# Start-up reordered: four weight pieces alongside the first normalisation, the other pieces after it, and a triangular first-layer product order on the tensor engine

A Trainium2 kernel in raw Bass, reviewed for correctness before it was run.

## The reference

~~~python
import numpy as np
import jax
import jax.numpy as jnp
def _softmax(x, axis=-1):
    return jax.nn.softmax(x, axis=axis)
def _gelu(x):
    return jax.nn.gelu(x, approximate=True)
def _silu(x):
    return jax.nn.silu(x)
def _sigmoid(x):
    return jax.nn.sigmoid(x)
def _layernorm(x, axis=-1, eps=1e-5):
    m = jnp.mean(x, axis=axis, keepdims=True)
    v = jnp.var(x, axis=axis, keepdims=True)
    return (x - m) / jnp.sqrt(v + eps)
def _scatter_add(tgt, idx, src, axis=0):
    return tgt.at[idx].add(src)
def _segment_sum(src, seg, n):
    return jax.ops.segment_sum(src, seg, n)
kernel_name = 'mk_conv_preact_d4_conv_nhwc1024_ceb4d6'
def setup_inputs(seed: int = 0):
    np.random.seed(seed)
    _w = jnp.asarray
    def _rec_inputs():
        import jax
        import jax.numpy as jnp
        _gk = jax.random.key(seed)
        x = 7.22e-05 + 1 * jax.random.normal(jax.random.fold_in(_gk, 1), (64, 16, 8, 1024), jnp.float32)
        return x
    x = _rec_inputs()
    def _L0_conv_setup():
        import jax, jax.numpy as jnp
        import numpy as np
        B, C, N, D = (64, 16, 8, 1024)
        key = jax.random.key(seed)
        k1, k2, k3 = jax.random.split(key, 3)
        coeffs = jax.random.normal(k1, (B, C, N, D), dtype=jnp.float32)
        bound = 1.0 / np.sqrt(D)
        W = jax.random.uniform(k2, (D, D), dtype=jnp.float32, minval=-bound, maxval=bound)
        b = jax.random.uniform(k3, (D,), dtype=jnp.float32, minval=-bound, maxval=bound)
        threshold = jnp.float32(0.1)
        return {'coeffs': coeffs, 'W': W, 'b': b, 'threshold': threshold}
    _L0_conv_all = _L0_conv_setup()
    _L0_conv_in = {k: v for k, v in _L0_conv_all.items() if k in ('W', 'b', 'threshold', )}
    del _L0_conv_all
    def _L1_conv_setup():
        import jax, jax.numpy as jnp
        import numpy as np
        B, C, N, D = (64, 16, 8, 1024)
        key = jax.random.key(seed)
        k1, k2, k3 = jax.random.split(key, 3)
        coeffs = jax.random.normal(k1, (B, C, N, D), dtype=jnp.float32)
        bound = 1.0 / np.sqrt(D)
        W = jax.random.uniform(k2, (D, D), dtype=jnp.float32, minval=-bound, maxval=bound)
        b = jax.random.uniform(k3, (D,), dtype=jnp.float32, minval=-bound, maxval=bound)
        threshold = jnp.float32(0.1)
        return {'coeffs': coeffs, 'W': W, 'b': b, 'threshold': threshold}
    _L1_conv_all = _L1_conv_setup()
    _L1_conv_in = {k: v for k, v in _L1_conv_all.items() if k in ('W', 'b', 'threshold', )}
    del _L1_conv_all
    def _L2_conv_setup():
        import jax, jax.numpy as jnp
        import numpy as np
        B, C, N, D = (64, 16, 8, 1024)
        key = jax.random.key(seed)
        k1, k2, k3 = jax.random.split(key, 3)
        coeffs = jax.random.normal(k1, (B, C, N, D), dtype=jnp.float32)
        bound = 1.0 / np.sqrt(D)
        W = jax.random.uniform(k2, (D, D), dtype=jnp.float32, minval=-bound, maxval=bound)
        b = jax.random.uniform(k3, (D,), dtype=jnp.float32, minval=-bound, maxval=bound)
        threshold = jnp.float32(0.1)
        return {'coeffs': coeffs, 'W': W, 'b': b, 'threshold': threshold}
    _L2_conv_all = _L2_conv_setup()
    _L2_conv_in = {k: v for k, v in _L2_conv_all.items() if k in ('W', 'b', 'threshold', )}
    del _L2_conv_all
    def _L3_conv_setup():
        import jax, jax.numpy as jnp
        import numpy as np
        B, C, N, D = (64, 16, 8, 1024)
        key = jax.random.key(seed)
        k1, k2, k3 = jax.random.split(key, 3)
        coeffs = jax.random.normal(k1, (B, C, N, D), dtype=jnp.float32)
        bound = 1.0 / np.sqrt(D)
        W = jax.random.uniform(k2, (D, D), dtype=jnp.float32, minval=-bound, maxval=bound)
        b = jax.random.uniform(k3, (D,), dtype=jnp.float32, minval=-bound, maxval=bound)
        threshold = jnp.float32(0.1)
        return {'coeffs': coeffs, 'W': W, 'b': b, 'threshold': threshold}
    _L3_conv_all = _L3_conv_setup()
    _L3_conv_in = {k: v for k, v in _L3_conv_all.items() if k in ('W', 'b', 'threshold', )}
    del _L3_conv_all
    return {
        "x": x,
        "L0_conv_W": _L0_conv_in["W"],
        "L0_conv_b": _L0_conv_in["b"],
        "L0_conv_threshold": _L0_conv_in["threshold"],
        "L1_conv_W": _L1_conv_in["W"],
        "L1_conv_b": _L1_conv_in["b"],
        "L1_conv_threshold": _L1_conv_in["threshold"],
        "L2_conv_W": _L2_conv_in["W"],
        "L2_conv_b": _L2_conv_in["b"],
        "L2_conv_threshold": _L2_conv_in["threshold"],
        "L3_conv_W": _L3_conv_in["W"],
        "L3_conv_b": _L3_conv_in["b"],
        "L3_conv_threshold": _L3_conv_in["threshold"],
    }
def reference(x, L0_conv_W, L0_conv_b, L0_conv_threshold, L1_conv_W, L1_conv_b, L1_conv_threshold, L2_conv_W, L2_conv_b, L2_conv_threshold, L3_conv_W, L3_conv_b, L3_conv_threshold):
    import jax
    import jax.numpy as jnp
    def _L0_conv_ref(coeffs, W, b, threshold):
        import jax, jax.numpy as jnp
        import numpy as np
        B, C, N, D = (64, 16, 8, 1024)
        gate = jax.nn.sigmoid(jnp.einsum('bcnd,ed->bcne', coeffs, W) + b)
        gated = coeffs * gate
        return jnp.where(jnp.abs(gated) < threshold, jnp.float32(0.0), gated)
    def _L1_conv_ref(coeffs, W, b, threshold):
        import jax, jax.numpy as jnp
        import numpy as np
        B, C, N, D = (64, 16, 8, 1024)
        gate = jax.nn.sigmoid(jnp.einsum('bcnd,ed->bcne', coeffs, W) + b)
        gated = coeffs * gate
        return jnp.where(jnp.abs(gated) < threshold, jnp.float32(0.0), gated)
    def _L2_conv_ref(coeffs, W, b, threshold):
        import jax, jax.numpy as jnp
        import numpy as np
        B, C, N, D = (64, 16, 8, 1024)
        gate = jax.nn.sigmoid(jnp.einsum('bcnd,ed->bcne', coeffs, W) + b)
        gated = coeffs * gate
        return jnp.where(jnp.abs(gated) < threshold, jnp.float32(0.0), gated)
    def _L3_conv_ref(coeffs, W, b, threshold):
        import jax, jax.numpy as jnp
        import numpy as np
        B, C, N, D = (64, 16, 8, 1024)
        gate = jax.nn.sigmoid(jnp.einsum('bcnd,ed->bcne', coeffs, W) + b)
        gated = coeffs * gate
        return jnp.where(jnp.abs(gated) < threshold, jnp.float32(0.0), gated)
    def _gn(v, G=32, eps=1e-5):
        B_, H_, W_, C_ = v.shape
        g = v.reshape(B_, H_, W_, G, C_ // G)
        m = jnp.mean(g, axis=(1, 2, 4), keepdims=True)
        s = jnp.var(g, axis=(1, 2, 4), keepdims=True)
        return ((g - m) / jnp.sqrt(s + eps)).reshape(v.shape)
    def _ln_c(v, eps=1e-6):
        m = jnp.mean(v, axis=-1, keepdims=True)
        s = jnp.var(v, axis=-1, keepdims=True)
        return (v - m) / jnp.sqrt(s + eps)
    def _ln_t(v, eps=1e-5):
        m = jnp.mean(v, axis=-1, keepdims=True)
        s = jnp.var(v, axis=-1, keepdims=True)
        return (v - m) / jnp.sqrt(s + eps)
    def _to_tokens(v):
        B_, H_, W_, C_ = v.shape
        return v.reshape(B_, H_ * W_, C_)
    def _from_tokens(t, like):
        return t.reshape(like.shape)
    x = x + _L0_conv_ref(_gn(x), L0_conv_W, L0_conv_b, L0_conv_threshold)
    x = x + _L1_conv_ref(_gn(x), L1_conv_W, L1_conv_b, L1_conv_threshold)
    x = x + _L2_conv_ref(_gn(x), L2_conv_W, L2_conv_b, L2_conv_threshold)
    x = x + _L3_conv_ref(_gn(x), L3_conv_W, L3_conv_b, L3_conv_threshold)
    return x
_drawn_inputs = setup_inputs
def setup_inputs(seed=0):
    import zlib
    import numpy as np
    out = dict(_drawn_inputs(seed))
    spreads = {}
    factors = {'L0_conv_b': 8.0, 'L1_conv_b': 26.46, 'L2_conv_b': 33.386, 'L3_conv_b': 40.787}
    for name, (base, spread) in spreads.items():
        noise = np.random.default_rng([zlib.crc32(name.encode()), seed]).standard_normal(out[name].shape)
        drawn = base * np.exp(spread * noise) if base else spread * noise
        out[name] = jnp.asarray(drawn.astype(out[name].dtype))
    for name, factor in factors.items():
        out[name] = (out[name] * factor).astype(out[name].dtype)
    return out
~~~

## The kernel before

This version passed the check below.

~~~python
from contextlib import ExitStack
import concourse.bass as bass
from concourse import mybir
P = 128
F32 = mybir.dt.float32
F16 = mybir.dt.float16
U32 = mybir.dt.uint32
ALU = mybir.AluOpType
ACT = mybir.ActivationFunctionType
LAYERS = 4
SAMPLES = 4
N_IN_SAMPLE = 128
ROWS = SAMPLES * N_IN_SAMPLE
EPS = 1e-5
X_SCALE = 256.0
W_SUM_LIMIT = 16384.0
W_SUM_FLOOR = 1e-30
GROUP = 4
AHEAD = 5
TURN = 32
def build(nc, x_dram, w_dram, b_dram, thr_dram, out_dram):
    blocks, chunks = x_dram.shape[0], x_dram.shape[1]
    tiles = chunks
    steps_per_block = LAYERS * tiles
    pieces = LAYERS * tiles
    piece = chunks * P
    with ExitStack() as ctx:
        def sb(name, shape, dt):
            return ctx.enter_context(nc.sbuf_tensor(name, shape, dt))
        def sem(name):
            return ctx.enter_context(nc.semaphore(name))
        w_hi = sb("w_hi", [P, LAYERS, tiles, piece], F16)
        w_lo = sb("w_lo", [P, LAYERS, tiles, piece], F16)
        resid = sb("resid", [P, chunks, ROWS], F32)
        normed = sb("normed", [P, chunks, ROWS], F32)
        n_hi = sb("n_hi", [P, 2, chunks, ROWS], F16)
        n_lo = sb("n_lo", [P, 2, chunks, ROWS], F16)
        gated = sb("gated", [P, 2, ROWS], F32)
        stage = sb("stage", [P, 4, ROWS], F32)
        stats = sb("stats", [P, 3, TURN], F32)
        stats_turned = sb("stats_turned", [P, 3, TURN], F32)
        group_stats = sb("group_stats", [P, 2, 2], F32)
        coef_turned = sb("coef_turned", [P, 2, 2], F32)
        coef = sb("coef", [P, 2, 2, TURN], F32)
        minus_half = sb("minus_half", [P, 1], F32)
        eps = sb("eps", [P, 1], F32)
        bias = sb("bias", [P, LAYERS, tiles], F32)
        threshold = sb("threshold", [P, LAYERS], F32)
        w_sum = sb("w_sum", [P, LAYERS, tiles], F32)
        w_max = sb("w_max", [P, LAYERS, tiles], F32)
        w_inv = sb("w_inv", [P, LAYERS, tiles], F32)
        w_scale = sb("w_scale", [P, LAYERS, tiles], F32)
        w_unscale = sb("w_unscale", [P, LAYERS, tiles], F32)
        z_scale = sb("z_scale", [P, LAYERS, tiles], F32)
        banks = ctx.enter_context(nc.psum_tensor("banks", [P, tiles, ROWS], F32))
        products = sem("products")
        gates = sem("gates")
        gated_ready = sem("gated_ready")
        magnitudes = sem("magnitudes")
        kept = sem("kept")
        summed = sem("summed")
        stats_ready = sem("stats_ready")
        turned = sem("turned")
        aggregated = sem("aggregated")
        inv_std = sem("inv_std")
        coef_ready = sem("coef_ready")
        spread = sem("spread")
        normed_ready = sem("normed_ready")
        hi_ready = sem("hi_ready")
        lo_ready = sem("lo_ready")
        var_eps = sem("var_eps")
        x_loaded = [sem(f"x_loaded{k}") for k in range(chunks)]
        stored = [sem(f"stored{j}") for j in range(4)]
        w_loaded = [sem(f"w_loaded{j}") for j in range(10)]
        w_summed = sem("w_summed")
        w_max_ready = sem("w_max_ready")
        w_limited = sem("w_limited")
        w_inverted = sem("w_inverted")
        w_scaled = sem("w_scaled")
        w_hi_ready = sem("w_hi_ready")
        w_ready = sem("w_ready")
        w_unscaled = sem("w_unscaled")
        z_scales = sem("z_scales")
        constants = sem("constants")
        params = sem("params")
        landings = [part[:, LAYERS - 1, 2 * j:2 * j + 2, :].rearrange("p a n -> p (a n)").bitcast(F32)
                    for j in range(tiles // 2) for part in (w_hi, w_lo)]
        landings += [stage[:, 2 * j:2 * j + 2, :].rearrange("p a n -> p (a n)") for j in range(2)]
        last_landings = [4, 5, 6, 8, 9, 7, 8, 9]
        def landing(q):
            layer, e = divmod(q, tiles)
            return last_landings[e] if layer == LAYERS - 1 else q % len(landings)
        def before(q):
            return max((r for r in range(q) if landing(r) == landing(q)), default=None)
        def loads_until(q):
            return 16 * sum(landing(r) == landing(q) for r in range(q + 1))
        def stage_piece(q):
            return landings[landing(q)]
        def lag(layer):
            return 2 if layer == LAYERS - 1 else 1
        def of_sample(ap, s):
            return ap.rearrange("p (h r q) -> p h r q", h=2, q=2)[:, s // 2, :, s % 2]
        def first_tile(blk, layer):
            return blk * steps_per_block + layer * tiles
        block = ctx.enter_context(nc.Block())
        @block.sync
        def _(sp):
            def load_x(blk, k):
                sp.dma_start(resid[:, k, :], x_dram[blk, k]).then_inc(x_loaded[k], 16)
            def load_w(q):
                if before(q) is not None:
                    sp.wait_ge(w_ready, before(q) + 1)
                sp.dma_start(stage_piece(q), w_dram[q // tiles, q % tiles]).then_inc(w_loaded[landing(q)], 16)
            def turn_over(blk, more):
                for k in range(chunks):
                    sp.wait_ge(summed, first_tile(blk, LAYERS - 1) + k + 1)
                    if more:
                        load_x(blk + 1, k)
                    sp.dma_start(out_dram[blk, k], stage[:, k % 4, :]).then_inc(stored[k % 4], 16)
            for k in range(chunks):
                load_x(0, k)
                load_w(k)
                if k == GROUP:
                    sp.dma_start(bias[:], b_dram).then_inc(params, 16)
                    sp.dma_start(threshold[:], thr_dram).then_inc(params, 16)
            for q in range(tiles, pieces):
                load_w(q)
            turn_over(0, True)
            with sp.Fori(1, blocks - 1) as blk:
                turn_over(blk, True)
            turn_over(blocks - 1, False)
            for j in range(4):
                sp.wait_ge(stored[j], 16 * blocks * chunks // 4)
        @block.tensor
        def _(pe):
            def wait_w(layer, e, first):
                if first:
                    pe.wait_ge(w_ready, layer * tiles + e + 1)
            def add_chunk(layer, e, k):
                for w, n in ((w_hi, n_hi), (w_hi, n_lo), (w_lo, n_hi)):
                    last = nc.tensor.matmul(
                        banks[:, e, :], w[:, layer, e, k * P:(k + 1) * P], n[:, layer % 2, k, :],
                        start=(k == 0 and w is w_hi and n is n_hi), stop=(k == chunks - 1 and w is w_lo))
                if k == chunks - 1:
                    last.then_inc(products, 1)
            def layer_products(blk, layer, first):
                base = first_tile(blk, layer)
                for k in range(chunks):
                    pe.wait_ge(lo_ready, base + k + 1)
                    for e in range(GROUP):
                        if k == 0:
                            wait_w(layer, e, first)
                            if not (first and layer == 0):
                                pe.wait_ge(kept, base - tiles + e + 1)
                        add_chunk(layer, e, k)
                for e in range(GROUP, tiles):
                    wait_w(layer, e, first)
                    if not (first and layer == 0):
                        pe.wait_ge(kept, base - tiles + e + 1)
                    for k in range(chunks):
                        add_chunk(layer, e, k)
            for layer in range(LAYERS):
                layer_products(0, layer, True)
            with pe.Fori(1, blocks) as blk:
                for layer in range(LAYERS):
                    layer_products(blk, layer, False)
        @block.scalar
        def _(act):
            def sum_piece(q):
                layer, e = divmod(q, tiles)
                act.wait_ge(w_loaded[landing(q)], loads_until(q))
                nc.scalar.activation(w_hi[:, layer, e, :], stage_piece(q), ACT.Abs,
                                     accum_out=w_sum[:, layer, e:e + 1]).then_inc(w_summed, 1)
            def gate(blk, layer, e):
                t = first_tile(blk, layer) + e
                act.wait_ge(products, t + 1)
                nc.scalar.activation(banks[:, e, :], banks[:, e, :], ACT.Sigmoid,
                                     bias=bias[:, layer, e:e + 1],
                                     scale=z_scale[:, layer, e:e + 1]).then_inc(gates, 1)
            def magnitude(blk, layer, e):
                t = first_tile(blk, layer) + e
                act.wait_ge(gated_ready, t + 1)
                nc.scalar.activation(banks[:, e, :], gated[:, e % 2, :], ACT.Abs).then_inc(magnitudes, 1)
            def normalise(n, k):
                act.wait_ge(spread, n + 1)
                for s in range(SAMPLES):
                    last = nc.scalar.activation(
                        of_sample(normed[:, k, :], s), of_sample(resid[:, k, :], s), ACT.Identity,
                        scale=coef[:, k % 2, 0, s:s + 1], bias=coef[:, k % 2, 1, s:s + 1])
                last.then_inc(normed_ready, 1)
            def high_part(n, k, half):
                act.wait_ge(normed_ready, n + 1)
                nc.scalar.activation(n_hi[:, half, k, :], normed[:, k, :], ACT.Copy,
                                     scale=X_SCALE).then_inc(hi_ready, 1)
            def finish(blk, layer, first=False, more=True):
                to_norm = first_tile(blk, layer) + tiles
                piece0 = (layer + 1) * tiles + AHEAD
                if first:
                    act.wait_ge(z_scales, layer + 1)
                for s in range(tiles + lag(layer) + 1):
                    k = s - lag(layer) - 1
                    if s < tiles:
                        gate(blk, layer, s)
                    if k >= 0 and more:
                        normalise(to_norm + k, k)
                    if s < tiles:
                        magnitude(blk, layer, s)
                    if k >= 0 and more:
                        high_part(to_norm + k, k, (layer + 1) % 2)
                    if first and s < tiles and piece0 + s < pieces:
                        sum_piece(piece0 + s)
            for k in range(chunks):
                if k == 0:
                    sum_piece(0)
                sum_piece(k + 1)
                normalise(k, k)
                high_part(k, k, 0)
            for q in range(chunks + 1, chunks + AHEAD):
                sum_piece(q)
            act.wait_ge(params, 32)
            for layer in range(LAYERS):
                finish(0, layer, first=True)
            with act.Fori(1, blocks - 1) as blk:
                for layer in range(LAYERS):
                    finish(blk, layer)
            for layer in range(LAYERS):
                finish(blocks - 1, layer, more=layer < LAYERS - 1)
        @block.vector
        def _(dve):
            def gating(blk, layer, e):
                t = first_tile(blk, layer) + e
                dve.wait_ge(gates, t + 1)
                nc.vector.tensor_tensor(gated[:, e % 2, :], normed[:, e, :], banks[:, e, :],
                                        ALU.mult).then_inc(gated_ready, 1)
            def keep(blk, layer, e):
                t = first_tile(blk, layer) + e
                dve.wait_ge(magnitudes, t + 1)
                nc.vector.scalar_tensor_tensor(
                    out=gated[:, e % 2, :], in0=banks[:, e, :], scalar=threshold[:, layer:layer + 1],
                    in1=gated[:, e % 2, :], op0=ALU.is_ge, op1=ALU.mult).then_inc(kept, 1)
            def statistics(n, k):
                for h in range(2):
                    half = resid[:, k, h * 2 * N_IN_SAMPLE:(h + 1) * 2 * N_IN_SAMPLE]
                    last = nc.vector.bn_stats(
                        stats[:, :, 2 * h:2 * h + 2].rearrange("p v s -> p s v"), half)
                last.then_inc(stats_ready, 1)
                dve.wait_ge(stats_ready, n + 1)
                nc.vector.transpose(stats_turned[:].rearrange("p v c -> p (v c)"),
                                    stats[:].rearrange("p v c -> p (v c)")).then_inc(turned, 1)
                dve.wait_ge(constants, 3)
                dve.wait_ge(turned, n + 1)
                nc.vector.bn_aggr(group_stats[:, k % 2, :],
                                  stats_turned[:].rearrange("p v c -> p c v")).then_inc(aggregated, 1)
            def spread_coef(n, k):
                dve.wait_ge(coef_ready, n + 1)
                nc.vector.transpose(coef[:, k % 2, :, :],
                                    coef_turned[:, k % 2, :].unsqueeze(2).to_broadcast([P, 2, TURN]))\
                    .then_inc(spread, 1)
            def low_part(n, k, half):
                dve.wait_ge(hi_ready, n + 1)
                nc.vector.scalar_tensor_tensor(
                    out=n_lo[:, half, k, :], in0=normed[:, k, :], scalar=X_SCALE,
                    in1=n_hi[:, half, k, :], op0=ALU.mult, op1=ALU.subtract).then_inc(lo_ready, 1)
            def scale_piece(q):
                layer, e = divmod(q, tiles)
                col = slice(e, e + 1)
                dve.wait_ge(w_limited, q + 1)
                nc.vector.reciprocal(w_inv[:, layer, col], w_max[:, layer, col]).then_inc(w_inverted, 1)
                dve.wait_ge(w_inverted, q + 1)
                nc.vector.tensor_scalar(w_scale[:, layer, col].bitcast(U32), w_inv[:, layer, col].bitcast(U32),
                                        0x7F800000, None, ALU.bitwise_and).then_inc(w_scaled, 1)
            def low_piece(q):
                layer, e = divmod(q, tiles)
                dve.wait_ge(w_hi_ready, q + 1)
                nc.vector.scalar_tensor_tensor(
                    out=w_lo[:, layer, e, :], in0=stage_piece(q), scalar=w_scale[:, layer, e:e + 1],
                    in1=w_hi[:, layer, e, :], op0=ALU.mult, op1=ALU.subtract).then_inc(w_ready, 1)
            def layer_scales(layer):
                nc.vector.reciprocal(w_unscale[:, layer, :], w_scale[:, layer, :]).then_inc(w_unscaled, 1)
                dve.wait_ge(w_unscaled, layer + 1)
                nc.vector.tensor_scalar(z_scale[:, layer, :], w_unscale[:, layer, :], 1.0 / X_SCALE, None,
                                        ALU.mult).then_inc(z_scales, 1)
            def finish(blk, layer, first=False, more=True):
                last_layer = layer == LAYERS - 1
                to_norm = first_tile(blk, layer) + tiles
                piece0 = (layer + 1) * tiles + AHEAD
                for s in range(tiles + lag(layer) + 1):
                    c, k = s - lag(layer), s - lag(layer) - 1
                    if k >= 0 and more:
                        spread_coef(to_norm + k, k)
                    if 2 <= s < tiles and last_layer:
                        dve.wait_ge(summed, first_tile(blk, layer) + s - 1)
                    if s < tiles:
                        gating(blk, layer, s)
                    if 0 <= c < tiles and more:
                        if last_layer:
                            dve.wait_ge(x_loaded[c], 16 * (blk + 2))
                        else:
                            dve.wait_ge(summed, first_tile(blk, layer) + c + 1)
                        statistics(to_norm + c, c)
                    if s < tiles:
                        keep(blk, layer, s)
                    if first and 1 <= s <= tiles and piece0 + s - 1 < pieces:
                        scale_piece(piece0 + s - 1)
                    if k >= 0 and more:
                        low_part(to_norm + k, k, (layer + 1) % 2)
                    if first and 2 <= s <= tiles + 1 and piece0 + s - 2 < pieces:
                        low_piece(piece0 + s - 2)
                if first and not last_layer:
                    layer_scales(layer + 1)
            nc.vector.memset(minus_half[:], -0.5).then_inc(constants, 1)
            nc.vector.memset(eps[:], EPS).then_inc(constants, 1)
            nc.vector.memset(stats[:], 1.0).then_inc(constants, 1)
            dve.wait_ge(constants, 3)
            for k in range(-1, chunks + 1):
                if k + 1 < chunks:
                    dve.wait_ge(x_loaded[k + 1], 16)
                    statistics(k + 1, k + 1)
                if 0 <= k < chunks:
                    spread_coef(k, k)
                if k > 0:
                    low_part(k - 1, k - 1, 0)
                if 0 <= k < chunks:
                    scale_piece(k)
                if k > 0:
                    low_piece(k - 1)
            layer_scales(0)
            for q in range(chunks, chunks + AHEAD):
                scale_piece(q)
                if q > chunks:
                    low_piece(q - 1)
            low_piece(chunks + AHEAD - 1)
            dve.wait_ge(params, 32)
            for layer in range(LAYERS):
                finish(0, layer, first=True)
            with dve.Fori(1, blocks - 1) as blk:
                for layer in range(LAYERS):
                    finish(blk, layer)
            for layer in range(LAYERS):
                finish(blocks - 1, layer, more=layer < LAYERS - 1)
        @block.gpsimd
        def _(pool):
            def coefficients(n, k):
                ring = k % 2
                mean, var = group_stats[:, ring, 0:1], group_stats[:, ring, 1:2]
                std_inv, shift = coef_turned[:, ring, 0:1], coef_turned[:, ring, 1:2]
                pool.wait_ge(aggregated, n + 1)
                nc.gpsimd.tensor_tensor(var, var, eps[:], ALU.add).then_inc(var_eps, 1)
                pool.wait_ge(var_eps, n + 1)
                nc.gpsimd.tensor_tensor(std_inv, var, minus_half[:], ALU.pow).then_inc(inv_std, 1)
                pool.wait_ge(constants, 3)
                pool.wait_ge(inv_std, n + 1)
                nc.gpsimd.tensor_scalar(shift, mean, std_inv, -1.0, ALU.mult, ALU.mult).then_inc(coef_ready, 1)
            def add(blk, layer, e, first):
                t = first_tile(blk, layer) + e
                pool.wait_ge(kept, t + 1)
                if layer < LAYERS - 1:
                    out = resid[:, e, :]
                else:
                    out = stage[:, e % 4, :]
                    if not first:
                        pool.wait_ge(stored[e % 4], 32 * blk + 16 * (e // 4))
                    elif e >= 4:
                        pool.wait_ge(stored[e % 4], 16)
                nc.gpsimd.tensor_tensor(out, resid[:, e, :], gated[:, e % 2, :], ALU.add).then_inc(summed, 1)
            def limit_piece(q):
                layer, e = divmod(q, tiles)
                col = slice(e, e + 1)
                pool.wait_ge(w_summed, q + 1)
                nc.gpsimd.partition_all_reduce(w_max[:, layer, col], w_sum[:, layer, col], P,
                                               bass.bass_isa.ReduceOp.max).then_inc(w_max_ready, 1)
                pool.wait_ge(w_max_ready, q + 1)
                nc.gpsimd.tensor_scalar(w_max[:, layer, col], w_max[:, layer, col], 1.0 / W_SUM_LIMIT,
                                        W_SUM_FLOOR, ALU.mult, ALU.max).then_inc(w_limited, 1)
            def split_piece(q):
                layer, e = divmod(q, tiles)
                pool.wait_ge(w_scaled, q + 1)
                nc.gpsimd.tensor_scalar(w_hi[:, layer, e, :], stage_piece(q), w_scale[:, layer, e:e + 1], 1.0,
                                        ALU.mult, ALU.mult).then_inc(w_hi_ready, 1)
            def finish(blk, layer, first=False, more=True):
                to_norm = first_tile(blk, layer) + tiles
                piece0 = (layer + 1) * tiles + AHEAD
                for s in range(tiles + lag(layer)):
                    c = s - lag(layer)
                    if first and 1 <= s <= tiles and piece0 + s - 1 < pieces:
                        limit_piece(piece0 + s - 1)
                    if c >= 0 and more:
                        coefficients(to_norm + c, c)
                    if s < tiles:
                        add(blk, layer, s, first)
                    if first and 1 <= s <= tiles and piece0 + s - 1 < pieces:
                        split_piece(piece0 + s - 1)
            pool.wait_ge(constants, 3)
            for k in range(chunks):
                coefficients(k, k)
                limit_piece(k)
                split_piece(k)
            limit_piece(chunks)
            for q in range(chunks, chunks + AHEAD):
                if q + 1 < chunks + AHEAD:
                    limit_piece(q + 1)
                split_piece(q)
            for layer in range(LAYERS):
                finish(0, layer, first=True)
            with pool.Fori(1, blocks - 1) as blk:
                for layer in range(LAYERS):
                    finish(blk, layer)
            for layer in range(LAYERS):
                finish(blocks - 1, layer, more=layer < LAYERS - 1)
def kernel(**inputs):
    import numpy as np
    import concourse.bacc as bacc
    from concourse.bass_utils import run_bass_kernel_spmd
    x = np.asarray(inputs["x"])
    d = x.shape[-1]
    chunks, blocks = d // P, x.shape[0] // SAMPLES
    xt = x.reshape(blocks, 2, 2, N_IN_SAMPLE, chunks, P).transpose(0, 4, 5, 1, 3, 2)
    w = [np.asarray(inputs[f"L{i}_conv_W"]).reshape(chunks, P, chunks, P).transpose(0, 3, 2, 1)
         for i in range(LAYERS)]
    b = [np.asarray(inputs[f"L{i}_conv_b"]).reshape(chunks, P).T for i in range(LAYERS)]
    thr = [np.broadcast_to(np.asarray(inputs[f"L{i}_conv_threshold"]).reshape(1, 1), (P, 1))
           for i in range(LAYERS)]
    arrays = {
        "x_t": np.ascontiguousarray(xt).reshape(blocks, chunks, P, ROWS),
        "w_t": np.ascontiguousarray(np.stack(w)).reshape(LAYERS, chunks, P, chunks * P),
        "b_t": np.ascontiguousarray(np.stack(b, axis=1)),
        "thr_t": np.ascontiguousarray(np.concatenate(thr, axis=1)),
    }
    nc = bacc.Bacc("TRN2", target_bir_lowering=False, num_devices=1)
    args = [nc.dram_tensor(name, a.shape, mybir.dt.from_np(a.dtype), kind="ExternalInput").ap()
            for name, a in arrays.items()]
    out = nc.dram_tensor("out_t", (blocks, chunks, P, ROWS), F32, kind="ExternalOutput").ap()
    build(nc, *args, out)
    r = run_bass_kernel_spmd(nc, [arrays], core_ids=[0])
    got = r.results[0]["out_t"].reshape(blocks, chunks, P, 2, N_IN_SAMPLE, 2)
    return np.ascontiguousarray(got.transpose(0, 3, 5, 4, 1, 2)).reshape(x.shape)
~~~

## The change

The start-up is rearranged so that the first block's normalisation is not held back by weight preparation. Only the first GROUP weight pieces are loaded and split beside the eight x chunks; pieces 4 to 12 follow. The tensor engine no longer needs all four pieces before it goes on to chunk 1: when piece k is ready it catches up on chunks 0..k, then takes each later chunk as that chunk is normalised. The first layer's scales are computed as soon as piece 7 has its scale, with an explicit wait for the scales they read.

~~~diff
--- before.py
+++ after.py
@@ -118,13 +118,13 @@
                         load_x(blk + 1, k)
                     sp.dma_start(out_dram[blk, k], stage[:, k % 4, :]).then_inc(stored[k % 4], 16)
             for k in range(chunks):
                 load_x(0, k)
-                load_w(k)
-                if k == GROUP:
-                    sp.dma_start(bias[:], b_dram).then_inc(params, 16)
-                    sp.dma_start(threshold[:], thr_dram).then_inc(params, 16)
-            for q in range(tiles, pieces):
+                if k < GROUP:
+                    load_w(k)
+            sp.dma_start(bias[:], b_dram).then_inc(params, 16)
+            sp.dma_start(threshold[:], thr_dram).then_inc(params, 16)
+            for q in range(GROUP, pieces):
                 load_w(q)
             turn_over(0, True)
             with sp.Fori(1, blocks - 1) as blk:
                 turn_over(blk, True)
@@ -145,14 +145,22 @@
                     last.then_inc(products, 1)
             def layer_products(blk, layer, first):
                 base = first_tile(blk, layer)
                 for k in range(chunks):
+                    if first and layer == 0:
+                        pe.wait_ge(lo_ready, base + k + 1)
+                        for e in range(min(k, GROUP)):
+                            add_chunk(layer, e, k)
+                        if k < GROUP:
+                            wait_w(layer, k, first)
+                            for earlier in range(k + 1):
+                                add_chunk(layer, k, earlier)
+                        continue
                     pe.wait_ge(lo_ready, base + k + 1)
                     for e in range(GROUP):
                         if k == 0:
                             wait_w(layer, e, first)
-                            if not (first and layer == 0):
-                                pe.wait_ge(kept, base - tiles + e + 1)
+                            pe.wait_ge(kept, base - tiles + e + 1)
                         add_chunk(layer, e, k)
                 for e in range(GROUP, tiles):
                     wait_w(layer, e, first)
                     if not (first and layer == 0):
@@ -208,15 +216,15 @@
                     if k >= 0 and more:
                         high_part(to_norm + k, k, (layer + 1) % 2)
                     if first and s < tiles and piece0 + s < pieces:
                         sum_piece(piece0 + s)
+            sum_piece(0)
             for k in range(chunks):
-                if k == 0:
-                    sum_piece(0)
-                sum_piece(k + 1)
+                if k + 1 < GROUP:
+                    sum_piece(k + 1)
                 normalise(k, k)
                 high_part(k, k, 0)
-            for q in range(chunks + 1, chunks + AHEAD):
+            for q in range(GROUP, tiles + AHEAD):
                 sum_piece(q)
             act.wait_ge(params, 32)
             for layer in range(LAYERS):
                 finish(0, layer, first=True)
@@ -275,8 +283,9 @@
                 nc.vector.scalar_tensor_tensor(
                     out=w_lo[:, layer, e, :], in0=stage_piece(q), scalar=w_scale[:, layer, e:e + 1],
                     in1=w_hi[:, layer, e, :], op0=ALU.mult, op1=ALU.subtract).then_inc(w_ready, 1)
             def layer_scales(layer):
+                dve.wait_ge(w_scaled, (layer + 1) * tiles)
                 nc.vector.reciprocal(w_unscale[:, layer, :], w_scale[:, layer, :]).then_inc(w_unscaled, 1)
                 dve.wait_ge(w_unscaled, layer + 1)
                 nc.vector.tensor_scalar(z_scale[:, layer, :], w_unscale[:, layer, :], 1.0 / X_SCALE, None,
                                         ALU.mult).then_inc(z_scales, 1)
@@ -319,18 +328,19 @@
                 if 0 <= k < chunks:
                     spread_coef(k, k)
                 if k > 0:
                     low_part(k - 1, k - 1, 0)
-                if 0 <= k < chunks:
+                if 0 <= k < GROUP:
                     scale_piece(k)
-                if k > 0:
+                if 0 < k <= GROUP:
                     low_piece(k - 1)
-            layer_scales(0)
-            for q in range(chunks, chunks + AHEAD):
+            for q in range(GROUP, tiles + AHEAD):
                 scale_piece(q)
-                if q > chunks:
+                if q == tiles - 1:
+                    layer_scales(0)
+                if q > GROUP:
                     low_piece(q - 1)
-            low_piece(chunks + AHEAD - 1)
+            low_piece(tiles + AHEAD - 1)
             dve.wait_ge(params, 32)
             for layer in range(LAYERS):
                 finish(0, layer, first=True)
             with dve.Fori(1, blocks - 1) as blk:
@@ -392,13 +402,14 @@
                         split_piece(piece0 + s - 1)
             pool.wait_ge(constants, 3)
             for k in range(chunks):
                 coefficients(k, k)
-                limit_piece(k)
-                split_piece(k)
-            limit_piece(chunks)
-            for q in range(chunks, chunks + AHEAD):
-                if q + 1 < chunks + AHEAD:
+                if k < GROUP:
+                    limit_piece(k)
+                    split_piece(k)
+            limit_piece(GROUP)
+            for q in range(GROUP, tiles + AHEAD):
+                if q + 1 < tiles + AHEAD:
                     limit_piece(q + 1)
                 split_piece(q)
             for layer in range(LAYERS):
                 finish(0, layer, first=True)
~~~

## The check

The check is the build for the chip, then a run in the instruction-level simulator with its race detector on. The run must end, and the outputs must be finite and agree with the reference within bounds. The ways it can end:

A. it passes
B. a data race: two accesses to the same memory (SBUF, PSUM or DRAM) that nothing orders, a PSUM bank conflict among them
C. a semaphore race: a wait that different increments can meet, or an increment or clear that is not ordered with a wait and can change what the wait sees
D. deadlock or hang: instructions wait on each other for ever, whether the build finds the cycle, the simulator stops, or the run times out
E. NaN or inf turns up in an output or on the way
F. wrong values: finite, but they differ from the reference by more than the check allows
G. a read of memory that was never written or still holds another tile's data, or an access out of bounds
H. the build refuses the kernel: no space, an operand or instruction that the hardware rules do not allow, or a check of the builder such as low-precision accumulation
I. the chip stops the program with an error

## The review, before the run

Sizes: chunks = tiles = 8, blocks = 16, pieces = 32, GROUP = 4, AHEAD = 5. Only the first block's start-up changes; the `Fori` bodies emit the same instructions as before.

**Piece sequences.** Every engine must handle pieces 0..12 once and in order, because waits are `q + 1`.
- ACT sums 0, then 1, 2, 3 in the chunk loop, then `range(GROUP, tiles + AHEAD)` = 4..12.
- Pool limits and splits 0..3, then limits 4, then limits 5..12 with splits 4..12.
- DVE scales 0..3 and 4..12. Its `low_piece` runs 0..3 at k = 1..4, 4..11 in the second loop, and 12 last.
- `finish(0, 0)` continues at `piece0` = 13, so there is no gap and no repeat.

**Deadlock.**
- DVE step 3 `scale_piece(3)` needs `w_limited` 4. That needs ACT's `sum_piece(3)`, which sits before `normalise(2)`, and `normalise(2)` needs only the spread made in step 2.
- Pool's `coefficients(4)` follows `split_piece(3)`, which needs `w_scaled` 4 from step 3. DVE waits for `coefficients(4)` only in step 4.
- `scale_piece(4)` waits for Pool's `limit_piece(4)`, behind `coefficients(7)` (`aggregated` 8, step 6) and `sum_piece(4)`, behind `high_part(7)` (spread 8, step 7). All of these precede it.
- In the second loop Pool limits q+1 before splitting q, and DVE scales q+1 before `low_piece(q)`, so they match.
- SP first blocks at piece 10, for `w_ready` 1, which DVE gives at step 1. No cycle was found.

**Landings.** Load order is still ascending, so `before(q)` and `loads_until(q)` keep their meaning. Piece 10 overwrites landing 0 only after `low_piece(0)`, which follows the sum and the split of piece 0. Layer 3's pieces are handled inside `finish`, unchanged.

**Tensor order.** At step k, tiles e < min(k, 4) take chunk k, and tile k takes chunks 0..k.
- Each tile thus sees chunks 0..7 ascending and once: `start` on chunk 0, `stop` on chunk 7.
- `lo_ready >= k+1` covers the earlier chunks, and `wait_w(layer, k, first)` covers the piece.
- Each tile has its own 2 KiB bank, so interleaved groups do not clear each other.
- `products` rises in the order e = 0..3 at k = 7, then 4..7. The floating-point order per tile is the same.
- Dropping the condition around `kept` is right, since the layer-0 first case leaves through `continue`.

**Scales, a place that could have broken.** `layer_scales(0)` used to follow `low_piece(7)`, which ordered it after the scales. Now it follows `scale_piece(7)` directly. The new `dve.wait_ge(w_scaled, (layer + 1) * tiles)` supplies the order: 8 of 8. Later calls need 16, 24, 32, when 21, 29, 32 have been issued. ACT waits for `z_scales`, incremented once per layer.

**Small rings: the place that deserves the least trust.** Previously Pool's split of the preceding piece also separated `coefficients(k)` from DVE's read of `coef_turned[k%2]` in `spread_coef(k-2)`. For k = 6 and 7 that separation is gone. What remains is `pool.wait_ge(aggregated, n + 1)`: `bn_aggr(k)` comes later on DVE than `spread_coef(k-2)`, behind DVE's own waits on `stats_ready` and `turned`. The passing version already relies on a later increment covering earlier instructions of the same engine, as with the two `bn_stats` where only the last signals. That closes it.
- `group_stats`: `spread_coef(k-2)` waits for `coef_ready` before `statistics(k)` rewrites the slot.
- `coef`: `low_part(k-2)` waits for `hi_ready`, hence for `normalise(k-2)`, before `spread_coef(k)`.
- `stats` and `stats_turned`: the same back-to-back pattern already existed at k = -1, 0.

**Other.** `params` gets two increments of 16 against a wait for 32. No shape, dtype, allocation or semaphore is new. No unwritten column is read: all eight layer-0 columns of `w_scale` exist at q = 7.

Chances: A 93%, B 3%, C 1%, D 1%, E 0.3%, F 0.7%, G 0.4%, H 0.4%, I 0.2%.
Forecast: A.

## The result

The version passed the check.

## An earlier try

An earlier version of this change failed with a data race:

~~~text
RaceCondition: Single-core race (core 0)
READ(w_scale) without proper synchronization with prior op WRITE(w_scale) which is DVE instruction #73, but this READ is only synchronized with DVE instructions through #72.
Prior Instruction I-3413 : DVE TensorScalarPtr wait:S[w_inverted]>=8 out=[dt.uint32@w_scale_set+7:[[32, 128], [1, 1]]] in=[dt.uint32@w_inv_set+7:[[32, 128], [1, 1]], 2139095040] op0=AluOpType.bitwise_and reverse0=False op1=AluOpType.bypass reverse1=False apply_transpose=False is_tensor_scalar_addr=False is_scalar_tensor_tensor=False is_tensor_tensor_scan=False negate_second_output=False  update:S[w_scaled]++1
Current Instruction I-3414 : DVE Reciprocal out=[dt.float32@w_unscale_set:[[32, 128], [1, 8]]] in=[dt.float32@w_scale_set:[[32, 128], [1, 8]]]  update:S[w_unscaled]++1
  Fi
~~~

From that version to this one:

~~~diff
--- before.py
+++ after.py
@@ -284,6 +284,7 @@
                     out=w_lo[:, layer, e, :], in0=stage_piece(q), scalar=w_scale[:, layer, e:e + 1],
                     in1=w_hi[:, layer, e, :], op0=ALU.mult, op1=ALU.subtract).then_inc(w_ready, 1)
             def layer_scales(layer):
+                dve.wait_ge(w_scaled, (layer + 1) * tiles)
                 nc.vector.reciprocal(w_unscale[:, layer, :], w_scale[:, layer, :]).then_inc(w_unscaled, 1)
                 dve.wait_ge(w_unscaled, layer + 1)
                 nc.vector.tensor_scalar(z_scale[:, layer, :], w_unscale[:, layer, :], 1.0 / X_SCALE, None,
~~~

## Which parts matter

Each of these was run through the same check:

- the change without its part at lines 122 to 126 (from `load_w(k)`) of the kernel before: passed the check
- the change without its part at lines 149 to 149 (from `pe.wait_ge(lo_ready, base + k + 1)`) of the kernel before: was refused by the build ("ValueError: I-280: sem-ge-imm wait on semaphore #104 (kept) compares with -7, which the hardware reads as unsigned 4294967289. A wait value must be between 0 and 2147483647. /   line 436, in kernel: r = run_bass_kernel_spmd(nc, [arrays], core_ids=[0])")
- the change without its part at lines 153 to 154 (from `if not (first and layer == 0):`) of the kernel before: passed the check

## Why

**The scales.** This is the place the evidence settles directly.

In the kernel before, `layer_scales(0)` stood after the loop whose last trip ran `low_piece(7)`. That piece waits `dve.wait_ge(w_hi_ready, q + 1)`. The increment comes from Pool's `split_piece(7)`, which waits `pool.wait_ge(w_scaled, q + 1)`. So the read of `w_scale` was ordered after the write of column 7 by a round trip through Pool, and no wait in `layer_scales` was needed.

The change calls `layer_scales(0)` at `q == tiles - 1`, straight after `scale_piece(7)`. The round trip is gone.

The earlier try made this move without a replacement, and the race detector refused it. The write at `w_scale_set+7` was DVE instruction #73, and the `Reciprocal` over `[1, 8]` was "only synchronized with DVE instructions through #72". `scale_piece` emits a reciprocal, a wait on `w_inverted`, then the write, so that wait accounts for the cover stopping one instruction short.

Program order on one engine did not count. The Trainium skill's page "VectorE: DVE Perf Modes" says likewise that the pipeline drain does not make a same-engine read after write safe.

The one added line, `dve.wait_ge(w_scaled, (layer + 1) * tiles)`, is the whole difference to the passing version. For layer 0 it needs 8, and exactly 8 increments precede it on DVE. The later calls need 16, 24 and 32, after 21, 29 and 32 increments. It cannot hang, because every increment stands earlier in the same stream. Placing the call before `scale_piece(7)` would make DVE wait for its own later instruction (not run).

**The tensor engine's first layer.** Two edits belong together: the new `if first and layer == 0:` block ending in `continue`, and the unconditional `kept` wait below it.
- Without the block, the build refused a `kept` wait that "compares with -7". This is `base - tiles + e + 1` with base 0, tiles 8 and e 0.
- With the block but the old condition left in place, the check passed. The `continue` already makes that condition redundant.

Inside the block, tile k takes chunks 0..k after `wait_w(layer, k, first)`, and afterwards one chunk per step through `range(min(k, GROUP))`. Each tile therefore gets chunks 0..7 once, ascending, with `start` on chunk 0. Each tile fills its own 2 KiB bank, so one group's `start` cannot clear another's bits. A bound of `min(k + 1, GROUP)` would issue products of tile k before `wait_w(layer, k, first)`, reading weight piece k with nothing to order the read after its preparation; the later `start` on chunk 0 would overwrite that early sum (not run).

**Load order.** With the load part left as it was, the check still passed. ACT's `sum_piece` waits on `w_loaded[landing(q)]` with `loads_until(q)`, Pool and DVE follow it through later semaphores, and pieces load in ascending order either way. That part is not needed for correctness.

**Piece counts.** ACT, Pool and DVE each handle pieces 0..3, then 4..12, and `finish(0, 0)` resumes at 13. All waits of the form `q + 1` depend on this. Ending one engine's second loop a piece early would leave the others waiting (not run).

**Rings.** For chunks 6 and 7, Pool no longer splits a piece between coefficients. What still protects `coef_turned` is `pool.wait_ge(aggregated, n + 1)`: `bn_aggr(k)` follows `spread_coef(k-2)` on DVE. The detector's wording, "through #72", fits a later completion covering earlier instructions of that engine. No run removes this order, so this point rests on the code and the clean pass.

**Not settled.** No run shows whether the start-up became faster, which was the purpose. No run isolates the new piece loops.

## On a chip

The simulator pass leaves open whether the new start-up saves time on a chip; nothing shown settles that. For the order of the `w_scale` read, the skill's VectorE page reports stale same-engine reads measured on trn2 where no semaphore stands between writer and reader, so the added wait matters there too.

## The review in hindsight

The forecast was right. The deciding step was under "Scales": "`layer_scales(0)` used to follow `low_piece(7)`, which ordered it after the scales. Now it follows `scale_piece(7)` directly", closed with "8 of 8". The earlier try shows that this was the place that breaks without its wait.

The tensor-engine step also held: "Dropping the condition around `kept` is right" rests on the `continue`, and the -7 refusal shows the dependence.

The ranking cannot be judged from the runs. It gave "the place that deserves the least trust" to the small rings, which no run tested apart; the one demonstrated race lay in the scales of the earlier try, before their wait was added. The review did not spell out the round trip through `w_hi_ready` and `w_scaled` that `low_piece(7)` had provided.

## What to carry to other kernels

When a call is moved earlier on one engine, find which waits used to stand between it and the writes it reads, including waits that reached back through another engine. If the move leaves them behind, add a wait on the writer's own semaphore and count its increments; program order on the Vector engine is not enough. When a guard is removed because a new branch takes its case, check that the branch really leaves, since a wait value built from a base can go negative.
